# Sharing the attention edge-bias fill between the Pool engine and the Scalar engine, with a new semaphore for the hand-over

A Trainium2 kernel in raw Bass, reviewed for correctness before it was run.

## The reference

~~~python
import numpy as np
import jax
import jax.numpy as jnp
def _softmax(x, axis=-1):
    return jax.nn.softmax(x, axis=axis)
def _gelu(x):
    return jax.nn.gelu(x, approximate=True)
def _silu(x):
    return jax.nn.silu(x)
def _sigmoid(x):
    return jax.nn.sigmoid(x)
def _layernorm(x, axis=-1, eps=1e-05):
    m = jnp.mean(x, axis=axis, keepdims=True)
    v = jnp.var(x, axis=axis, keepdims=True)
    return (x - m) / jnp.sqrt(v + eps)
def _scatter_add(tgt, idx, src, axis=0):
    return tgt.at[idx].add(src)
def _segment_sum(src, seg, n):
    return jax.ops.segment_sum(src, seg, n)
kernel_name = 'mk_decoder_preln_d1_seqx_r4_eb4815'
def setup_inputs(seed: int=0):
    np.random.seed(seed)
    _w = jnp.asarray
    def _rec_inputs():
        import jax
        import jax.numpy as jnp
        _rk = jax.random.key(seed)
        x = 7.22e-05 + 1 * jax.random.normal(jax.random.fold_in(_rk, 1), (8, 512, 256), jnp.float32)
        _lenS = 512 - jax.random.randint(jax.random.fold_in(_rk, 7), (8,), 0, max(1, 512 // 4) + 1, jnp.int32)
        _lenS2 = 1601 - jax.random.randint(jax.random.fold_in(_rk, 8), (8,), 0, max(1, 1601 // 4) + 1, jnp.int32)
        _ctx_1024P = jax.random.normal(jax.random.fold_in(_rk, 11), (8, 16, 256), jnp.float32)
        _ctx_1024c = jax.random.dirichlet(jax.random.fold_in(_rk, 511), 0.3 * jnp.ones((16,), jnp.float32), (8, 1601))
        _ctx_1024t = jnp.einsum('bsk,bkd->bsd', _ctx_1024c, _ctx_1024P)
        _ctx_1024t = _ctx_1024t * jax.lax.rsqrt(jnp.mean(jnp.square(_ctx_1024t)) + 1e-12) * 0.953939
        ctx_1024 = 4.13588e-05 + 0.999923 * (_ctx_1024t + 0.3 * jax.random.normal(jax.random.fold_in(_rk, 611), (8, 1601, 256), jnp.float32))
        return (x, ctx_1024)
    x, ctx_1024 = _rec_inputs()
    def _L0_attn_setup():
        import jax, jax.numpy as jnp
        import numpy as np
        E = 256
        H = 16
        HD = E // H
        MAX_REL = 20
        key = jax.random.key(seed)
        ks = jax.random.split(key, 12)
        B, S = (4, 256)
        def lin_w(k):
            return jax.random.normal(k, (E, E), dtype=jnp.float32) * (1.0 / np.sqrt(E))
        return {'hidden_states': jax.random.normal(ks[0], (B, S, E), dtype=jnp.float32), 'Wq': lin_w(ks[1]), 'bq': jnp.zeros((E,), jnp.float32), 'Wk': lin_w(ks[2]), 'bk': jnp.zeros((E,), jnp.float32), 'Wv': lin_w(ks[3]), 'bv': jnp.zeros((E,), jnp.float32), 'Wo': lin_w(ks[4]), 'bo': jnp.zeros((E,), jnp.float32), 'rel_k': jax.random.uniform(ks[5], (2 * MAX_REL + 1, HD), jnp.float32, -0.24, 0.24), 'rel_v': jax.random.uniform(ks[6], (2 * MAX_REL + 1, HD), jnp.float32, -0.24, 0.24)}
    _L0_attn_all = _L0_attn_setup()
    _L0_attn_in = {k: v for k, v in _L0_attn_all.items() if k in ('Wq', 'bq', 'Wk', 'bk', 'Wv', 'bv', 'Wo', 'bo', 'rel_k', 'rel_v')}
    del _L0_attn_all
    def _L0_xattn_setup():
        import jax, jax.numpy as jnp
        import numpy as np
        DIM = 256
        HEADS = 16
        DIM_HEAD = 64
        INNER = HEADS * DIM_HEAD
        MLP = 1024
        EPS = 1e-05
        def _layernorm(x, g, b):
            mu = jnp.mean(x, axis=-1, keepdims=True)
            var = jnp.mean(jnp.square(x - mu), axis=-1, keepdims=True)
            return (x - mu) * jax.lax.rsqrt(var + EPS) * g + b
        def _l2norm(x):
            n = jnp.sqrt(jnp.sum(jnp.square(x), axis=-1, keepdims=True))
            return x / jnp.maximum(n, 1e-12)
        def _split_heads(x, B, N):
            return x.reshape(B, N, HEADS, DIM_HEAD).transpose(0, 2, 1, 3)
        key = jax.random.key(seed)
        ks = jax.random.split(key, 16)
        B, N = (4, 512)
        s = 0.02
        return {'Q': jax.random.normal(ks[0], (B, N, DIM), jnp.float32), 'K': jax.random.normal(ks[1], (B, N, DIM), jnp.float32), 'V': jax.random.normal(ks[2], (B, N, DIM), jnp.float32), 'wq': jax.random.normal(ks[3], (DIM, INNER), jnp.float32) * s, 'wk': jax.random.normal(ks[4], (DIM, INNER), jnp.float32) * s, 'wv': jax.random.normal(ks[5], (DIM, INNER), jnp.float32) * s, 'wo': jax.random.normal(ks[6], (INNER, DIM), jnp.float32) * s, 'bo': jnp.zeros((DIM,), jnp.float32), 'w1': jax.random.normal(ks[7], (DIM, MLP), jnp.float32) * s, 'b1': jnp.zeros((MLP,), jnp.float32), 'w2': jax.random.normal(ks[8], (MLP, DIM), jnp.float32) * s, 'b2': jnp.zeros((DIM,), jnp.float32), 'ln1_g': jnp.ones((DIM,), jnp.float32), 'ln1_b': jnp.zeros((DIM,), jnp.float32), 'ln2_g': jnp.ones((DIM,), jnp.float32), 'ln2_b': jnp.zeros((DIM,), jnp.float32)}
    _L0_xattn_all = _L0_xattn_setup()
    _L0_xattn_in = {k: v for k, v in _L0_xattn_all.items() if k in ('wq', 'wk', 'wv', 'wo', 'bo', 'w1', 'b1', 'w2', 'b2', 'ln1_g', 'ln1_b', 'ln2_g', 'ln2_b')}
    del _L0_xattn_all
    def _L0_ffn_setup():
        import jax, jax.numpy as jnp
        import numpy as np
        BLOCK = 16
        _GRID = jnp.array([0.0, 0.5, 1.0, 1.5, 2.0, 3.0, 4.0, 6.0], dtype=jnp.float32)
        _MID = jnp.array([0.25, 0.75, 1.25, 1.75, 2.5, 3.5, 5.0], dtype=jnp.float32)
        def fp4_quant_dequant(x):
            shape = x.shape
            xb = x.reshape(shape[:-1] + (shape[-1] // BLOCK, BLOCK))
            scale = jnp.max(jnp.abs(xb), axis=-1, keepdims=True) / 6.0
            scale = jnp.maximum(scale, jnp.float32(1e-12))
            xn = xb / scale
            idx = jnp.searchsorted(_MID, jnp.abs(xn))
            q = _GRID[idx] * jnp.sign(xn) * scale
            return q.reshape(shape)
        def fp4_linear(x, w):
            xq = fp4_quant_dequant(x)
            wq = fp4_quant_dequant(w)
            return jnp.einsum('bsk,nk->bsn', xq, wq)
        key = jax.random.key(seed)
        k1, k2, k3, k4 = jax.random.split(key, 4)
        H, I = (256, 704)
        x = jax.random.normal(k1, (4, 1024, H), dtype=jnp.float32)
        w_gate = jax.random.normal(k2, (I, H), dtype=jnp.float32) * 0.02
        w_up = jax.random.normal(k3, (I, H), dtype=jnp.float32) * 0.02
        w_down = jax.random.normal(k4, (H, I), dtype=jnp.float32) * 0.02
        return {'x': x, 'w_gate': w_gate, 'w_up': w_up, 'w_down': w_down}
    _L0_ffn_all = _L0_ffn_setup()
    _L0_ffn_in = {k: v for k, v in _L0_ffn_all.items() if k in ('w_gate', 'w_up', 'w_down')}
    del _L0_ffn_all
    return {'x': x, 'ctx_1024': ctx_1024, 'L0_attn_Wq': _L0_attn_in['Wq'], 'L0_attn_bq': _L0_attn_in['bq'], 'L0_attn_Wk': _L0_attn_in['Wk'], 'L0_attn_bk': _L0_attn_in['bk'], 'L0_attn_Wv': _L0_attn_in['Wv'], 'L0_attn_bv': _L0_attn_in['bv'], 'L0_attn_Wo': _L0_attn_in['Wo'], 'L0_attn_bo': _L0_attn_in['bo'], 'L0_attn_rel_k': _L0_attn_in['rel_k'], 'L0_attn_rel_v': _L0_attn_in['rel_v'], 'L0_xattn_wq': _L0_xattn_in['wq'], 'L0_xattn_wk': _L0_xattn_in['wk'], 'L0_xattn_wv': _L0_xattn_in['wv'], 'L0_xattn_wo': _L0_xattn_in['wo'], 'L0_xattn_bo': _L0_xattn_in['bo'], 'L0_xattn_w1': _L0_xattn_in['w1'], 'L0_xattn_b1': _L0_xattn_in['b1'], 'L0_xattn_w2': _L0_xattn_in['w2'], 'L0_xattn_b2': _L0_xattn_in['b2'], 'L0_xattn_ln1_g': _L0_xattn_in['ln1_g'], 'L0_xattn_ln1_b': _L0_xattn_in['ln1_b'], 'L0_xattn_ln2_g': _L0_xattn_in['ln2_g'], 'L0_xattn_ln2_b': _L0_xattn_in['ln2_b'], 'L0_ffn_w_gate': _L0_ffn_in['w_gate'], 'L0_ffn_w_up': _L0_ffn_in['w_up'], 'L0_ffn_w_down': _L0_ffn_in['w_down']}
def reference(x, ctx_1024, L0_attn_Wq, L0_attn_bq, L0_attn_Wk, L0_attn_bk, L0_attn_Wv, L0_attn_bv, L0_attn_Wo, L0_attn_bo, L0_attn_rel_k, L0_attn_rel_v, L0_xattn_wq, L0_xattn_wk, L0_xattn_wv, L0_xattn_wo, L0_xattn_bo, L0_xattn_w1, L0_xattn_b1, L0_xattn_w2, L0_xattn_b2, L0_xattn_ln1_g, L0_xattn_ln1_b, L0_xattn_ln2_g, L0_xattn_ln2_b, L0_ffn_w_gate, L0_ffn_w_up, L0_ffn_w_down):
    import jax
    import jax.numpy as jnp
    def _L0_attn_ref(hidden_states, Wq, bq, Wk, bk, Wv, bv, Wo, bo, rel_k, rel_v):
        import jax, jax.numpy as jnp
        import numpy as np
        E = 256
        H = 16
        HD = E // H
        MAX_REL = 20
        B, S, _ = hidden_states.shape
        scale = jnp.sqrt(jnp.float32(HD))
        def proj(W, b):
            return (hidden_states @ W.T + b).reshape(B, S, H, HD).transpose(0, 2, 1, 3)
        q = proj(Wq, bq)
        k = proj(Wk, bk)
        v = proj(Wv, bv)
        pos = jnp.arange(S)
        idx = jnp.clip(pos[None, :] - pos[:, None], -MAX_REL, MAX_REL) + MAX_REL
        rk2 = rel_k[idx]
        rv2 = rel_v[idx]
        attn1 = jnp.einsum('bhqd,bhkd->bhqk', q, k)
        attn2 = jnp.einsum('bhqd,qkd->bhqk', q, rk2)
        attn = jax.nn.softmax((attn1 + attn2) / scale, axis=-1)
        w1 = jnp.einsum('bhqk,bhkd->bhqd', attn, v)
        w2 = jnp.einsum('bhqk,qkd->bhqd', attn, rv2)
        x = (w1 + w2).transpose(0, 2, 1, 3).reshape(B, S, E)
        out = x @ Wo.T + bo
        return out
    def _L0_xattn_ref(Q, K, V, wq, wk, wv, wo, bo, w1, b1, w2, b2, ln1_g, ln1_b, ln2_g, ln2_b):
        import jax, jax.numpy as jnp
        import numpy as np
        DIM = 256
        HEADS = 16
        DIM_HEAD = 64
        INNER = HEADS * DIM_HEAD
        MLP = 1024
        EPS = 1e-05
        def _layernorm(x, g, b):
            mu = jnp.mean(x, axis=-1, keepdims=True)
            var = jnp.mean(jnp.square(x - mu), axis=-1, keepdims=True)
            return (x - mu) * jax.lax.rsqrt(var + EPS) * g + b
        def _l2norm(x):
            n = jnp.sqrt(jnp.sum(jnp.square(x), axis=-1, keepdims=True))
            return x / jnp.maximum(n, 1e-12)
        def _split_heads(x, B, N):
            return x.reshape(B, N, HEADS, DIM_HEAD).transpose(0, 2, 1, 3)
        B, Nq, _ = Q.shape
        Nk = K.shape[1]
        Qn = _layernorm(Q, ln1_g, ln1_b)
        Kn = _layernorm(K, ln1_g, ln1_b)
        Vn = _layernorm(V, ln1_g, ln1_b)
        q = _split_heads(Qn @ wq, B, Nq)
        k = _split_heads(Kn @ wk, B, Nk)
        v = _split_heads(Vn @ wv, B, Nk)
        qn = _l2norm(q)
        kn = _l2norm(k)
        attn = jnp.einsum('bhqd,bhkd->bhqk', qn, kn)
        out = jnp.einsum('bhqk,bhkd->bhqd', attn, v)
        out = out.transpose(0, 2, 1, 3).reshape(B, Nq, INNER)
        x = Q + out @ wo + bo
        xn = _layernorm(x, ln2_g, ln2_b)
        h = jax.nn.gelu(xn @ w1 + b1, approximate=False)
        return x + h @ w2 + b2
    def _L0_ffn_ref(x, w_gate, w_up, w_down):
        import jax, jax.numpy as jnp
        import numpy as np
        BLOCK = 16
        _GRID = jnp.array([0.0, 0.5, 1.0, 1.5, 2.0, 3.0, 4.0, 6.0], dtype=jnp.float32)
        _MID = jnp.array([0.25, 0.75, 1.25, 1.75, 2.5, 3.5, 5.0], dtype=jnp.float32)
        def fp4_quant_dequant(x):
            shape = x.shape
            xb = x.reshape(shape[:-1] + (shape[-1] // BLOCK, BLOCK))
            scale = jnp.max(jnp.abs(xb), axis=-1, keepdims=True) / 6.0
            scale = jnp.maximum(scale, jnp.float32(1e-12))
            xn = xb / scale
            idx = jnp.searchsorted(_MID, jnp.abs(xn))
            q = _GRID[idx] * jnp.sign(xn) * scale
            return q.reshape(shape)
        def fp4_linear(x, w):
            xq = fp4_quant_dequant(x)
            wq = fp4_quant_dequant(w)
            return jnp.einsum('bsk,nk->bsn', xq, wq)
        gate = fp4_linear(x, w_gate)
        y = fp4_linear(x, w_up)
        h = jax.nn.silu(gate) * y
        return fp4_linear(h, w_down)
    x = x + _L0_attn_ref(_layernorm(x, axis=-1), L0_attn_Wq, L0_attn_bq, L0_attn_Wk, L0_attn_bk, L0_attn_Wv, L0_attn_bv, L0_attn_Wo, L0_attn_bo, L0_attn_rel_k, L0_attn_rel_v)
    x = x + _L0_xattn_ref(_layernorm(x, axis=-1), ctx_1024, ctx_1024, L0_xattn_wq, L0_xattn_wk, L0_xattn_wv, L0_xattn_wo, L0_xattn_bo, L0_xattn_w1, L0_xattn_b1, L0_xattn_w2, L0_xattn_b2, L0_xattn_ln1_g, L0_xattn_ln1_b, L0_xattn_ln2_g, L0_xattn_ln2_b)
    x = x + _L0_ffn_ref(_layernorm(x, axis=-1), L0_ffn_w_gate, L0_ffn_w_up, L0_ffn_w_down)
    return x
_drawn_inputs = setup_inputs
def setup_inputs(seed=0):
    import zlib
    import numpy as np
    out = dict(_drawn_inputs(seed))
    spreads = {'L0_attn_bq': (0.0, 0.8),
     'L0_attn_bk': (0.0, 0.8),
     'L0_attn_bv': (0.0, 0.1),
     'L0_attn_bo': (0.0, 0.1),
     'L0_xattn_bo': (0.0, 0.8),
     'L0_xattn_b1': (0.0, 0.8),
     'L0_xattn_b2': (0.0, 0.8),
     'L0_xattn_ln1_g': (1.0, 0.2),
     'L0_xattn_ln1_b': (0.0, 0.1),
     'L0_xattn_ln2_g': (1.0, 0.6),
     'L0_xattn_ln2_b': (0.0, 0.8)}
    factors = {'L0_attn_rel_k': 5.003,
     'L0_xattn_w1': 7.086,
     'L0_xattn_w2': 6.595,
     'L0_ffn_w_gate': 8.0,
     'L0_ffn_w_up': 8.0,
     'L0_ffn_w_down': 8.0}
    for name, (base, spread) in spreads.items():
        noise = np.random.default_rng([zlib.crc32(name.encode()), seed]).standard_normal(out[name].shape)
        drawn = base * np.exp(spread * noise) if base else spread * noise
        out[name] = jnp.asarray(drawn.astype(out[name].dtype))
    for name, factor in factors.items():
        out[name] = (out[name] * factor).astype(out[name].dtype)
    return out
~~~

## The kernel before

This version passed the check below.

Parts that the change does not touch are left out, as marked.

~~~python
import numpy as np
NB, S, E, H, HD = 8, 512, 256, 16, 16
T = S // 128
MAX_REL = 20
BAND = 2 * MAX_REL
NREL = BAND + 1
PAD = MAX_REL
ROW = PAD + S + PAD
WIN = 128 + BAND
SKEW = WIN + 1
REGION = 128 * SKEW
CTX = 1601
CT = (CTX + 127) // 128
CLAST = CTX - (CT - 1) * 128
XH, XD = 16, 64
INNER = XH * XD
NM = INNER // 128
MLP = 1024
NF = MLP // 128
FF = 704
NFF = (FF + 127) // 128
FLAST = FF - (NFF - 1) * 128
QB = 16
EPS = 1e-5
HG = 4
NG = H // HG
GR = 88
NGR = FF // GR
BIG = 3.0e38
ARENA = 25952
HC = H // 2
TAB0 = HC * NREL + 5 * 64 + 3 * E
START_MEMSETS = 3
PARTS = 3
SLOTS_Q = (0, 0, 0, 1, 1, 1, 2, 2)
SLOTS_K = (0, 1, 2, 0, 1, 2, 0, 1)
OWN = {"dve_start": 110, "dve_prep": 8, "dve_norm": 2, "dve_scale": 1, "dve_attn": 9, "dve_tail": 124,
       "pool_start": 10, "pool_affine": 1, "pool_fill": 1, "pool_tail": 20}
def build(nc, bass, mybir, d, out):
    from contextlib import ExitStack
    f32, bf16 = mybir.dt.float32, mybir.dt.bfloat16
    ALU, ACT, AX = mybir.AluOpType, mybir.ActivationFunctionType, mybir.AxisListType
    ds = bass.ds
    ctx = ExitStack()
    with ctx:
        def sb(name, shape, dt=f32):
            return ctx.enter_context(nc.sbuf_tensor(name, shape, dt))
        starts = []
        def sem(name, start=1):
            made = ctx.enter_context(nc.semaphore(name))
# ... lines 51 to 67 left out
        M = sb("M", [128, NM, E])
# ... lines 69 to 98 left out
        P = carve(2 * HG * ROW, (2 * HG, ROW))
# ... lines 100 to 102 left out
        AT = carve(2 * 640, (2, 5, 128), only_attn)
# ... lines 104 to 115 left out
        GT = carve(2048, (2, NM, 128), kns_at)
        KVT = carve(1024, (NM, 128))
# ... lines 118 to 136 left out
        PS = ctx.enter_context(nc.psum_tensor("PS", [128, 8 * 512], f32))
        def bank(i, lo=0, hi=512, parts=128):
            return PS[0:parts, i * 512 + lo:i * 512 + hi]
        bias_scr, prob_scr, q_scr, k_scr = d["bias_scr"], d["prob_scr"], d["q_scr"], d["k_scr"]
        waits_alone = sem("waits_alone")
# ... lines 142 to 181 left out
        r_dve = sem("r_dve")
        e_ready = sem("e_ready")
        xb_ready = sem("xb_ready")
        bias_stored = sem("bias_stored")
        ctx_loaded = [sem("ctx_loaded0"), sem("ctx_loaded1")]
        cz_ready = sem("cz_ready", 5)
        caff_ready = sem("caff_ready", 5)
        ct_psum = sem("ct_psum", 5)
        ct_ready = sem("ct_ready", 5)
        ck_psum = sem("ck_psum", 5)
        kc_ready = sem("kc_ready", 5)
        csq_ready = sem("csq_ready", 5)
        cs_ready = sem("cs_ready", 5)
        cg_done = sem("cg_done", 5)
        g_act = sem("g_act")
        g_dve = sem("g_dve")
        gt_psum = sem("gt_psum")
        gt_act = sem("gt_act")
        gt_dve = sem("gt_dve")
        kvt_psum = sem("kvt_psum")
        kvt_ready = sem("kvt_ready")
        m_psum = sem("m_psum")
        m_act = sem("m_act")
        m_dve = sem("m_dve")
        part0_ready = sem("part0_ready")
        rest_ready = sem("rest_ready")
        part1_ready = sem("part1_ready")
        part2_ready = sem("part2_ready")
        parts_stored = sem("parts_stored")
        k_loaded = sem("k_loaded")
        q_loaded = [sem(f"q_loaded{g}") for g in range(NG)]
        scores_ready = sem("scores_ready")
        scores_biased = sem("scores_biased", 5)
        bias_filled = sem("bias_filled", 3)
        win_loaded = [sem("win_loaded0"), sem("win_loaded1")]
        probs_ready = sem("probs_ready", 5)
        p_stored = [sem("p_stored0"), sem("p_stored1")]
        transposed = sem("transposed", 5)
        pt_copied = [sem("pt_act"), sem("pt_dve")]
        pv_done = sem("pv_done", 3)
        o_evac = sem("o_evac")
        mass_mul = sem("mass_mul", 3)
        mass_red = sem("mass_red")
        band_loaded = sem("band_loaded")
        fa_psum = sem("fa_psum")
        fa_act = sem("fa_act")
        fa_dve = sem("fa_dve")
        f_psum = sem("f_psum")
        attn_ready = sem("attn_ready")
        at_psum = sem("at_psum")
        aT_ready = sem("aT_ready")
        wo_psum = sem("wo_psum")
        x1_ready = sem("x1_ready")
        rl_ready = sem("rl_ready")
        qx_ready = sem("qx_ready")
        qz_ready = sem("qz_ready")
        qaff_ready = sem("qaff_ready")
        qnT_psum = sem("qnT_psum")
        qnT_ready = sem("qnT_ready")
        xq_psum = sem("xq_psum")
        sq_ready = sem("sq_ready")
        qn_ready = sem("qn_ready")
        qt_psum = sem("qt_psum")
        qt_act = sem("qt_act")
# ... lines 246 to 277 left out
        class Steps:
# ... lines 279 to 285 left out
            def close(self):
                assert self.n == OWN[self.name], (self.name, self.n)
        def bcast(v, n):
            return v.unsqueeze(2).broadcast_to([v.shape[0], v.shape[1], n])
        def root(pool, x, start, done, n):
            pool.wait_ge(start, n + 1)
            pool.sem_inc(waits_alone, 1)
            pool.tensor_tensor(x, x, mhalf[0:x.shape[0], 0:x.shape[1]], ALU.pow).then_inc(done, 1)
        def layernorm(eng, st, srcs, outs, done, var, inv, turn, parts=128):
# ... lines 295 to 304 left out
            for i, x in enumerate(srcs):
                eng.tensor_scalar(outs[i], x, mv[0:parts, i, 0:1], rstd[0:parts, i:i + 1],
                                  ALU.subtract, ALU.mult).then_inc(done, 1)
        def quant_scale(eng, st, X, p, parts, n, k):
            nb = n // QB
# ... lines 310 to 312 left out
            eng.wait_ge(st.sem, st.all())
            st(eng.tensor_scalar(qsc[0:parts, p, 0:nb], am[0:parts, p, 0:nb], 1.0 / 6.0, 1e-12, ALU.mult, ALU.max))
            eng.wait_ge(st.sem, st.all())
            st(eng.tensor_scalar(qhs[0:parts, p, 0:nb], qsc[0:parts, p, 0:nb], 0.5, None, ALU.mult))
            st(eng.reciprocal(qrc[0:parts, p, 0:nb], qsc[0:parts, p, 0:nb]))
            eng.wait_ge(st.sem, st.all())
            eng.tensor_tensor(qv[0:parts, p, 0:n].rearrange("p (b c) -> p b c", c=QB),
                              X.rearrange("p (b c) -> p b c", c=QB), bcast(qrc[0:parts, p, 0:nb], QB),
                              ALU.mult).then_inc(quant_v, 1)
        def quant_abs(eng, p, parts, n, k):
            eng.wait_ge(quant_v, k + 2)
            eng.activation(qa[0:parts, p, 0:n], qv[0:parts, p, 0:n], ACT.Abs).then_inc(quant_a, 1)
            eng.activation(qs[0:parts, p, 0:n], qv[0:parts, p, 0:n], ACT.Sign).then_inc(quant_a, 1)
        def quant_count(eng, st, p, parts, n, k):
            a, c, t = qa[0:parts, p, 0:n], qc[0:parts, p, 0:n], qv[0:parts, p, 0:n]
            eng.wait_ge(quant_a, 2 * k + 3)
            st(eng.tensor_scalar(c, a, 5.0, 2.0, ALU.is_gt, ALU.mult))
            st(eng.tensor_scalar(t, a, 0.25, None, ALU.is_gt))
            eng.wait_ge(st.sem, st.all())
            for m in (3.5, 2.5):
                st(eng.scalar_tensor_tensor(c, a, m, c, ALU.is_gt, ALU.add))
                eng.wait_ge(st.sem, st.all())
            st(eng.scalar_tensor_tensor(c, c, 2.0, t, ALU.mult, ALU.add))
            eng.wait_ge(st.sem, st.all())
            for m in (1.75, 1.25):
                st(eng.scalar_tensor_tensor(c, a, m, c, ALU.is_gt, ALU.add))
                eng.wait_ge(st.sem, st.all())
            eng.scalar_tensor_tensor(c, a, 0.75, c, ALU.is_gt, ALU.add).then_inc(quant_c, 1)
        def quant_finish(eng, st, X, p, parts, n, k):
            nb = n // QB
            eng.wait_ge(quant_a, 2 * k + 3)
            st(eng.tensor_tensor(qh[0:parts, p, 0:n].rearrange("p (b c) -> p b c", c=QB),
                                 qs[0:parts, p, 0:n].rearrange("p (b c) -> p b c", c=QB),
                                 bcast(qhs[0:parts, p, 0:nb], QB), ALU.mult))
            eng.wait_ge(quant_c, k + 2)
            eng.wait_ge(st.sem, st.all())
            eng.tensor_tensor(X, qc[0:parts, p, 0:n], qh[0:parts, p, 0:n], ALU.mult).then_inc(quant_out, 1)
        wjobs = [("g", GR, 2 * E, i) for i in range(NGR // 2)] + [("u", GR, 2 * E, i) for i in range(NGR // 2)] \
            + [("d", 128, FF, i) for i in range(2)]
        NQ0 = len(wjobs)
        QPB = 2 * T
        def wsrc(kind, i):
            if kind == "d":
                return raw_wd[:, i, :]
            return (raw_wg if kind == "g" else raw_wu)[0:GR, 2 * i:2 * i + 2, :].rearrange("p a b -> p (a b)")
        def ctx_tiles(eng, body):
            with eng.Fori(0, CMAIN // 4) as it:
                for q in range(4):
                    body(4 * it + q, q)
            for i in range(CMAIN, CT):
                body(i, i % 4)
        CMAIN = (CT - 2) // 4 * 4
        AHEAD = HG
        CSTEP = CT + 3
        def cdone(b, i):
            return b * CSTEP + i + 5
        def is_last(i):
            return isinstance(i, int) and i == CT - 1
        def crows(i):
            return CLAST if is_last(i) else 128
        def cinc(i):
            return 4 if is_last(i) else 1
        def exists(i):
            return not isinstance(i, int) or i < CT
        with nc.Block() as first:
            @first.sync
            def _(sp):
                for which, value in starts:
                    sp.sem_inc(which, value)
        block = ctx.enter_context(nc.Block())
        @block.sync
        def _(sp):
            n_attn = 0
            for dst, src in ((ident, "ident"), (mass_mask, "mass_mask"), (pair_mask, "pair_mask"),
                             (rows, "rows"), (cols, "cols"), (bdk, "bdk"), (bdv, "bdv"), (bdr, "bdr")):
                sp.dma_start(dst[:], d[src]).then_inc(consts_loaded, 16)
            sp.dma_start(rel0, d["rel0"]).then_inc(consts_loaded, 16)
            sp.dma_start(mask32, d["right_mask"]).then_inc(consts_loaded, 16)
            for dst, src in ((raw_wg[0:GR], "w_gate"), (raw_wu[0:GR], "w_up"), (raw_wd[:], "w_down")):
                sp.dma_start(dst, d[src]).then_inc(ffn_w_loaded, 16)
            for dst, src in ((wq_s, "wq"), (wk_s, "wk"), (wv_s, "wv"), (wo_s, "wo")):
                sp.dma_start(dst[:], d[src]).then_inc(attn_w_loaded, 16)
            for dst, src in ((cwk, "cwk"), (cwv, "cwv"), (cwo, "cwo"), (cwq, "cwq"), (w1, "w1"), (w2, "w2")):
# ... lines 396 to 401 left out
            with sp.Fori(0, NB) as b:
                sp.wait_ge(y2_res, T * b + 1)
                sp.sem_inc(waits_alone, 1)
                sp.dma_start(xin[:], d["x"][ds(b, 1)].rearrange("o (t p) e -> p (o t) e", p=128)).then_inc(x_loaded, 16)
                def load_ctx(i, q):
                    n, p = crows(i), q % 2
                    sp.wait_ge(caff_ready, cdone(b, i - 2) + 1)
                    sp.sem_inc(waits_alone, 1)
                    sp.dma_start(cin[0:n, p, :], d["ctx"][ds(b, 1), ds(i * 128, n), :].rearrange("o p e -> (o p) e"))\
                        .then_inc(ctx_loaded[p], 16)
                sp.wait_ge(xnT_ready, 2 * (b + 1) + 1)
# ... lines 413 to 435 left out
                def load_q(t, g):
                    for slot, part in enumerate(SLOTS_Q):
                        sp.dma_start(Qp[slot * HD:(slot + 1) * HD, g * HG:(g + 1) * HG, :],
                                     q_scr[part, g * HG * HD:(g + 1) * HG * HD, ds(t * 128, 128)]
                                     .rearrange("(h d) s -> d h s", d=HD)).then_inc(q_loaded[g], 16)
                for slot, part in enumerate(SLOTS_K):
                    sp.dma_start(Kp[slot * HD:(slot + 1) * HD, :, :], k_scr[part].rearrange("(h d) s -> d h s", d=HD))\
                        .then_inc(k_loaded, 16)
                for g in range(NG):
                    load_q(0, g)
                sp.wait_ge(bias_stored, 16 * T * (b + 1) + 1)
                sp.sem_inc(waits_alone, 1)
                sp.wait_ge(e_ready, b + 2)
                sp.sem_inc(waits_alone, 1)
                sp.wait_ge(m_dve, 4 * (b + 1) + 1)
# ... lines 451 to 460 left out
                def store_probs(t, g):
                    sp.wait_ge(probs_ready, 4 + (b * T + t) * H + (g + 1) * HG + 1)
                    sp.sem_inc(waits_alone, 1)
                    sp.dma_start(prob_scr[ds(t, 1), g * HG:(g + 1) * HG, 0:128 * WIN]
                                 .rearrange("o h (p r) -> p (o h) r", r=WIN),
                                 P[:, (g % 2) * HG:(g % 2 + 1) * HG, ds(t * 128, WIN)]).then_inc(p_stored[g % 2], 16)
                def load_band(t, g):
                    sp.wait_ge(p_stored[g % 2], 16 * ((b * T + t) * 2 + g // 2 + 1) + 1)
                    sp.sem_inc(waits_alone, 1)
                    sp.dma_start(Pband[:, ds(t, 1), g * HG:(g + 1) * HG, :].rearrange("p o h r -> p (o h) r"),
                                 prob_scr[ds(t, 1), g * HG:(g + 1) * HG, :]
                                 .rearrange("o h (p r) -> p (o h) r", r=SKEW)[:, :, 0:BAND]).then_inc(band_loaded, 16)
                def attn_tile(t, last):
                    for g in range(NG):
                        if g + 2 < NG:
# ... lines 476 to 490 left out
                attn_tile(T - 1, True)
                sp.wait_ge(band_loaded, 16 * T * NG * (b + 1) + 1)
                sp.sem_inc(waits_alone, 1)
                for t in range(T):
                    sp.wait_ge(out_ready, T * b + t + 2)
                    sp.sem_inc(waits_alone, 1)
                    sp.dma_start(out[ds(b, 1), t * 128:(t + 1) * 128, :].rearrange("o p e -> (o p) e"),
                                 yout[:, t, :]).then_inc(out_stored, 16)
                sp.wait_ge(out_stored, 16 * T * (b + 1) + 1)
                sp.sem_inc(waits_alone, 1)
        @block.gpsimd
        def _(pool):
# ... lines 503 to 514 left out
            with pool.Fori(0, NB) as b:
                root(pool, rstd[:, 0:T], x_var, x_rstd, b + 1)
                pool.wait_ge(xn_ready, T * (b + 1) + 1)
                pool.sem_inc(waits_alone, 1)
                pool.tensor_tensor(xin[:], xin[:], rows[:, V_BO:V_BO + 1, :].broadcast_to([128, T, E]), ALU.add)\
                    .then_inc(xb_ready, 1)
                pool.wait_ge(v_ready, 2 * (b + 1) + 1)
                pool.sem_inc(waits_alone, 1)
                for t in range(T - 1):
                    pool.tensor_copy(Vsel[:, t, 0:t + 1, :], Vsel[:, T - 1, 0:t + 1, :]).then_inc(vsel_ready, 1)
                    pool.tensor_tensor(Vsel[:, t, t + 1:T, :], Vsel[:, T - 1, t + 1:T, :],
                                       rows[:, V_EDGE:V_EDGE + 1, :].broadcast_to([128, T - 1 - t, E]), ALU.add)\
                        .then_inc(vsel_ready, 1)
                pool.wait_ge(r_act, T * (b + 1) + 1)
                pool.sem_inc(waits_alone, 1)
                pool.wait_ge(r_dve, T * (b + 1) + 1)
                pool.sem_inc(waits_alone, 1)
                pool.tensor_copy(edge[:], Rb[:, :, :, BAND]).then_inc(e_ready, 1)
                def affine(i, q):
                    n, p = crows(i), q % 2
# ... lines 535 to 539 left out
                    pool.sem_inc(waits_alone, 1)
                    st(pool.tensor_tensor(Kn[0:n, q, :], cin[0:n, p, :], rows[0:n, V_G1, :], ALU.mult))
                    pool.wait_ge(st.sem, st.all())
                    pool.sem_inc(waits_alone, 1)
                    pool.tensor_tensor(Kn[0:n, q, :], Kn[0:n, q, :], rows[0:n, V_B1, :], ALU.add)\
                        .then_inc(caff_ready, cinc(i))
                    st.close()
                def norm_root(i, q):
                    root(pool, rn[0:crows(i), q % 2, :], c_norm, c_rnorm, b * CT + i + 1)
                affine(0, 0)
                affine(1, 1)
                affine(2, 2)
                norm_root(0, 0)
                def ctx_pool(i, q):
                    if exists(i + 3):
                        affine(i + 3, (q + 3) % 4)
                    if exists(i + 1):
                        norm_root(i + 1, q + 1)
                ctx_tiles(pool, ctx_pool)
                pool.wait_ge(m_dve, 4 * (b + 1) + 1)
                pool.sem_inc(waits_alone, 1)
                pool.wait_ge(m_act, 4 * (b + 1) + 1)
                pool.sem_inc(waits_alone, 1)
                pool.memset(P[:, :, 0:PAD], 0.0).then_inc(setup_pool, 1)
                pool.memset(P[:, :, PAD + S:ROW], 0.0).then_inc(setup_pool, 1)
                pool.memset(Bt[:, :, 0:PAD], 0.0).then_inc(setup_pool, 1)
                pool.memset(Bt[:, :, PAD + S:ROW], 0.0).then_inc(setup_pool, 1)
                pool.wait_ge(setup_pool, START_MEMSETS + 4 * (b + 1) + 1)
                pool.sem_inc(waits_alone, 1)
                def fill(t, g):
                    m = (b * T + t) * NG + g
                    lo = (g % 2) * HG
                    stt = Steps(pool_fill, "pool_fill", m)
                    pool.wait_ge(scores_biased, m * HG + 1)
                    pool.sem_inc(waits_alone, 1)
                    stt(pool.tensor_tensor(
                        Bt[:, lo:lo + HG, PAD:PAD + S],
                        right_mask[:, ds(384 - t * 128, S)].unsqueeze(1).broadcast_to([128, HG, S]),
                        bcast(edge[:, ds(t, 1), g * HG:(g + 1) * HG].rearrange("p o h -> p (o h)"), S), ALU.mult))
                    pool.wait_ge(stt.sem, stt.all())
                    pool.sem_inc(waits_alone, 1)
                    pool.wait_ge(win_loaded[g % 2], 16 * ((b * T + t) * 2 + g // 2 + 1) + 1)
                    pool.sem_inc(waits_alone, 1)
                    pool.tensor_tensor(Bt[:, lo:lo + HG, ds(t * 128, WIN)], Bt[:, lo:lo + HG, ds(t * 128, WIN)],
                                       Wn[:, lo:lo + HG, :], ALU.add).then_inc(bias_filled, 1)
                def edge_mass(t, g):
                    m = (b * T + t) * NG + g
                    pool.wait_ge(probs_ready, 4 + (m + 1) * HG + 1)
                    pool.sem_inc(waits_alone, 1)
                    pool.wait_ge(mass_red, m + 1)
                    pool.sem_inc(waits_alone, 1)
                    pool.tensor_tensor(prod[:], P[:, (g % 2) * HG:(g % 2 + 1) * HG, ds(t * 128 + BAND, 128)],
                                       mass_mask[:].unsqueeze(1).broadcast_to([128, HG, 128]), ALU.mult)\
                        .then_inc(mass_mul, 1)
                def attn_pool(t, last):
                    for g in range(NG):
                        if g + 2 < NG:
                            fill(t, g + 2)
                        elif not last:
                            fill(t + 1, g + 2 - NG)
                        edge_mass(t, g)
                fill(0, 0)
                fill(0, 1)
                with pool.Fori(0, T - 1) as t:
                    attn_pool(t, False)
                attn_pool(T - 1, True)
                st = Steps(pool_tail, "pool_tail", b)
                root(pool, rstd[:, 0:T], t_var, t_rstd, 4 * b + 1)
                root(pool, rstd[:, 0:T], t_var, t_rstd, 4 * b + 2)
                for t in range(T):
                    pool.wait_ge(qz_ready, T * b + t + 2)
                    pool.sem_inc(waits_alone, 1)
                    st(pool.tensor_tensor(Qn[:, t, :], Qn[:, t, :], rows[:, V_G1, :], ALU.mult))
                    pool.wait_ge(st.sem, st.all())
                    pool.sem_inc(waits_alone, 1)
# ... lines 615 to 620 left out
                for t in range(T):
                    pool.wait_ge(yz_ready, T * b + t + 2)
                    pool.sem_inc(waits_alone, 1)
                    st(pool.tensor_tensor(yn[:, t, :], yn[:, t, :], rows[:, V_G2, :], ALU.mult))
                    pool.wait_ge(st.sem, st.all())
                    pool.sem_inc(waits_alone, 1)
# ... lines 627 to 644 left out
        def _(act):
            for k, (kind, parts, n, i) in enumerate(wjobs):
                quant_abs(act, k % 2, parts, n, k)
            with act.Fori(0, NB) as b:
                act.wait_ge(xnT_psum, 2 * b + 2)
                act.sem_inc(waits_alone, 1)
                act.activation(xnT[:, 0, :], bank(0), ACT.Copy).then_inc(xnT_ready, 1)
                for c in range(2):
                    act.wait_ge(k_psum, 2 * b + c + 2)
                    act.activation(KT[:, c, :], bank(2 + c), ACT.Identity, bias=cols[:, 2 + c:3 + c]).then_inc(kT_ready, 1)
                for j in range(2):
                    act.wait_ge(v_psum, 2 * b + j + 2)
                    act.activation(Vsel[:, T - 1, 2 * j:2 * j + 2, :].rearrange("p a b -> p (a b)"), bank(6 + j), ACT.Copy)\
                        .then_inc(v_ready, 1)
                act.wait_ge(kT_ready, 2 * (b + 1) + 1)
                act.activation(kparts[:, 0], KT[:], ACT.Copy).then_inc(part0_ready, 1)
                act.wait_ge(qT_ready, 2 * (b + 1) + 1)
                act.activation(qparts[:, 0], QT[:], ACT.Copy).then_inc(part0_ready, 1)
                act.wait_ge(out_stored, 16 * T * b + 1)
                for t in range(T):
                    act.wait_ge(r_psum, 8 * b + 2 * t + 2)
                    act.activation(Rb[:, t, 0:8, :].rearrange("p h r -> p (h r)"), bank(4 + 2 * t % 4, 0, 8 * NREL), ACT.Copy)\
                        .then_inc(r_act, 1)
                for i, (parts, rest) in enumerate(((kparts, Krest), (qparts, Qrest))):
                    act.wait_ge(rest_ready, 2 * b + i + 2)
                    act.activation(parts[:, 1], rest[:], ACT.Copy).then_inc(part1_ready, 1)
                act.wait_ge(part2_ready, 2 * (b + 1) + 1)
                def copy_ct(i, p):
# ... lines 673 to 675 left out
                    act.activation(cnT[:, p, :, 0:n],
                                   bank(6 + p, 0, 256).rearrange("p (c t) -> p c t", c=2)[:, :, 0:n], ACT.Copy)\
                        .then_inc(ct_ready, cinc(i))
                def copy_k(i, q):
                    n = crows(i)
                    act.wait_ge(ck_psum, cdone(b, i) + 1)
                    act.wait_ge(cg_done, cdone(b, i - 4) + 1)
                    act.activation(kns[0:n, q, :], PS[0:n, 4 * 512:6 * 512], ACT.Copy).then_inc(kc_ready, cinc(i))
                def square(i, q):
                    n = crows(i)
                    act.wait_ge(kc_ready, cdone(b, i) + 1)
                    act.wait_ge(c_norm, b * CT + i + 1)
                    act.activation(csq[0:n], kns[0:n, q, :], ACT.Square).then_inc(csq_ready, cinc(i))
                copy_ct(0, 0)
                copy_ct(1, 1)
                copy_k(0, 0)
                square(0, 0)
                copy_ct(2, 0)
                copy_k(1, 1)
                square(1, 1)
                def ctx_act(i, q):
                    if exists(i + 2):
                        copy_k(i + 2, (q + 2) % 4)
                    if exists(i + 3):
                        copy_ct(i + 3, (q + 3) % 2)
                    if exists(i + 2):
                        square(i + 2, (q + 2) % 4)
                ctx_tiles(act, ctx_act)
                act.wait_ge(cg_done, cdone(b, CT - 1) + 1)
                act.wait_ge(parts_stored, 16 * 2 * PARTS * (b + 1) + 1)
                for j in (0, 2):
                    act.activation(Gs[:, 2 * j:2 * j + 2, :].rearrange("p a b -> p (a b)"), bank(j), ACT.Copy).then_inc(g_act, 1)
                for c in range(2):
                    act.wait_ge(gt_psum, 4 * b + 2 * c + 2)
                    act.activation(GT[:, c, 0:4, :].rearrange("p a b -> p (a b)"), bank(4 + 2 * c), ACT.Copy).then_inc(gt_act, 1)
                for j in (0, 2):
                    act.wait_ge(m_psum, 4 * b + j + 2)
                    act.activation(M[:, 2 * j:2 * j + 2, :].rearrange("p a b -> p (a b)"), bank(2 + j), ACT.Copy)\
                        .then_inc(m_act, 2)
                act.wait_ge(m_dve, 4 * (b + 1) + 1)
                act.wait_ge(setup_pool, START_MEMSETS + 4 * (b + 1) + 1)
                def exps(t, h):
                    g, j = divmod(h, HG)
                    tile = b * T + t
                    u, m = tile * H + h, tile * NG + g
                    if j == 0:
                        act.wait_ge(transposed, m * HG + 1)
                        act.wait_ge(mass_mul, m + 2)
                        act.wait_ge(p_stored[g % 2], 16 * (tile * 2 + g // 2) + 1)
                    act.wait_ge(scores_biased, 4 + u + 2)
                    act.activation(P[:, (g % 2) * HG + j, PAD:PAD + S], Sb[:, h % 2, :], ACT.Exp, bias=nmax[:, j:j + 1],
                                   scale=-1.0, accum_out=lsum[:, ds(t, 1), h]).then_inc(probs_ready, 1)
                def evac(t, h):
                    act.wait_ge(transposed, 4 + (b * T + t) * H + h + 2)
                    act.wait_ge(pv_done, (b * T + t) * H + h + 2)
                    act.activation(PTs[:, 0, :], bank(4), ACT.Copy).then_inc(pt_copied[0], 1)
                def attn_act(t, last):
                    for h in range(H):
                        if h + AHEAD < H:
                            exps(t, h + AHEAD)
                        elif not last:
                            exps(t + 1, h + AHEAD - H)
                        if h % 2 == 0:
                            evac(t, h)
                    act.wait_ge(pv_done, 2 + (b * T + t + 1) * H + 1)
                    act.activation(Oraw[:, ds(t, 1), :].rearrange("p o e -> p (o e)"), bank(6, 0, E), ACT.Copy).then_inc(o_evac, 1)
                for h in range(AHEAD):
                    exps(0, h)
                with act.Fori(0, T - 1) as t:
                    attn_act(t, False)
                attn_act(T - 1, True)
                for t in range(T):
                    act.wait_ge(fa_psum, 2 * (T * b + t) + 2)
                    if t >= 2:
                        act.wait_ge(f_psum, T * b + t)
                    act.activation(AT[:, t % 2, 0:4, :].rearrange("p a b -> p (a b)"), bank(2 * (t % 2)), ACT.Copy)\
                        .then_inc(fa_act, 1)
                for t in range(T):
                    act.wait_ge(at_psum, T * b + t + 2)
                    if t >= 2:
                        act.wait_ge(wo_psum, T * b + t)
                    act.activation(aT[:, t % 2, :, :].rearrange("p a b -> p (a b)"), bank(6 + t % 2, 0, 256), ACT.Copy)\
                        .then_inc(aT_ready, 1)
                act.wait_ge(qnT_psum, 2 * b + 2)
                act.activation(QnT[:, 0, :], bank(0), ACT.Copy).then_inc(qnT_ready, 1)
                for t in range(T + 1):
                    if t < T:
                        act.wait_ge(xq_psum, T * b + t + 2)
                        if t:
                            act.wait_ge(qn_ready, T * b + t + 1)
                        act.activation(sq, PS[:, (2 + 2 * (t % 2)) * 512:(4 + 2 * (t % 2)) * 512], ACT.Square).then_inc(sq_ready, 1)
                    if t:
                        act.wait_ge(qt_psum, 2 * (T * b + t - 1) + 2)
                        if t >= 2:
                            act.wait_ge(o_psum, T * b + t)
                        act.activation(qnT[:, 0:4, :].rearrange("p a b -> p (a b)"), bank(6), ACT.Copy).then_inc(qt_act, 1)
                act.wait_ge(ynT_psum, 2 * b + 2)
                act.activation(ynT[:, 0, :], bank(2), ACT.Copy).then_inc(ynT_ready, 1)
                for f in range(NF):
                    act.wait_ge(h_psum, NF * b + f + 2)
# ... lines 776 to 778 left out
                act.wait_ge(xqT_psum, 2 * b + 2)
                act.activation(xqT[:, 0, :], bank(2), ACT.Copy).then_inc(xqT_ready, 1)
                for t in range(T + 2):
                    if t < T:
# ... lines 783 to 789 left out
                    if t >= 2:
                        act.wait_ge(ht_psum, T * b + t)
                        if t >= 4:
                            act.wait_ge(dn_psum, T * b + t - 3 + 1)
                        act.activation(hqT[:, t % 2, 0:4, :].rearrange("p a b -> p (a b)"), bank(6), ACT.Copy)\
                            .then_inc(ht_act, 1)
        @block.vector
        def _(dve):
            st = Steps(dve_start, "dve_start")
            dve.wait_ge(consts_loaded, 16 * 10 + 1)
            dve.sem_inc(waits_alone, 1)
            dve.tensor_copy(right_mask[:], mask32).then_inc(tables_ready, 1)
            o = HC * NREL
            dve.tensor_tensor(bdk[:], bdk[:], rel0[:, 0:o], ALU.subtract).then_inc(tables_ready, 1)
# ... lines 804 to 837 left out
            with dve.Fori(0, NB) as b:
# ... lines 839 to 886 left out
                def scale_k(i, q):
                    n = crows(i)
                    dve.wait_ge(c_rnorm, b * CT + i + 2)
                    k = kns[0:n, q, :].rearrange("p (h c) -> p h c", c=XD)
                    dve.tensor_tensor(k, k, bcast(rn[0:n, q % 2, :], XD), ALU.mult).then_inc(cs_ready, cinc(i))
                for i in range(3):
                    norm_stats(i, i % 2)
# ... lines 894 to 911 left out
                for j in range(2):
                    dve.wait_ge(kvt_psum, 2 * b + j + 2)
                    dve.tensor_tensor(KVT[:, 4 * j:4 * j + 4, :], bank(j).rearrange("p (a b) -> p a b", a=4),
                                      pair_mask[:].unsqueeze(1).broadcast_to([128, 4, 128]), ALU.mult).then_inc(kvt_ready, 1)
                for j in (1, 3):
                    dve.wait_ge(m_psum, 4 * b + j + 2)
# ... lines 918 to 920 left out
                def bias(t, h):
# ... lines 922 to 924 left out
                    if j == 0:
                        dve.wait_ge(bias_filled, 2 + tile * NG + g + 2)
                    dve.wait_ge(scores_ready, u + 2)
                    dve.wait_ge(probs_ready, u + 4)
                    dve.sem_inc(waits_alone, 1)
                    dve.tensor_tensor_reduce(out=Sb[:, h % 2, :], in0=bank(j), in1=Bt[:, (g % 2) * HG + j, PAD:PAD + S],
                                             scale=-0.25, scalar=BIG, op0=ALU.add, op1=ALU.min,
                                             accum_out=nmax[:, j:j + 1]).then_inc(scores_biased, 1)
                def evac(t, h):
                    dve.wait_ge(transposed, 4 + (b * T + t) * H + h + 2)
                    dve.wait_ge(pv_done, (b * T + t) * H + h + 2)
                    dve.tensor_copy(PTs[:, 1, :], bank(5)).then_inc(pt_copied[1], 1)
                def sum_mass(t, g):
                    dve.wait_ge(mass_mul, 2 + (b * T + t) * NG + g + 2)
                    dve.tensor_reduce(mass[:, ds(t, 1), g * HG:(g + 1) * HG].rearrange("p o h -> p (o h)"), prod, AX.X, ALU.add)\
                        .then_inc(mass_red, 1)
                def attn_dve(t, last):
                    for h in range(H):
                        if h + AHEAD < H:
# ... lines 944 to 993 left out
                def scale_q(t):
# ... lines 995 to 1002 left out
                    dve.tensor_tensor(qn[:, p, :].rearrange("p (h c) -> p h c", c=XD),
                                      PS[:, (2 + 2 * p) * 512:(4 + 2 * p) * 512].rearrange("p (h c) -> p h c", c=XD),
                                      bcast(rn[:, p, :], XD), ALU.mult).then_inc(qn_ready, 1)
                for t in range(T + 2):
                    if t < T:
# ... lines 1008 to 1037 left out
                for t in range(T + 2):
                    if t < T:
                        g0 = (t % 2) * 3 * 512
                        dve.wait_ge(silu_ready, T * b + t + 2)
                        dve.tensor_tensor(gs[:, t % 2, :], gs[:, t % 2, :], PS[:, g0 + FF:g0 + 2 * FF], ALU.mult).then_inc(hh_ready, 1)
                        dve.wait_ge(hh_ready, T * b + t + 2)
                        quant_scale(dve, st, gs[:, t % 2, :], t % 2, 128, FF, NQ0 + b * QPB + T + t)
# ... lines 1045 to 1056 left out
        def _(pe):
# ... lines 1058 to 1063 left out
            for k, (kind, parts, n, i) in enumerate(wjobs):
# ... lines 1065 to 1071 left out
                else:
                    for a in range(2):
                        for c in range(2):
                            last = tr(bank(a, c * 128, c * 128 + GR), qw[0:GR, k % 2, (2 * a + c) * 128:(2 * a + c + 1) * 128])
                last.then_inc(qwT_psum, 1)
            pe.wait_ge(qwT_ready, 2 * NQ0 + 1)
            pe.wait_ge(attn_w_loaded, 16 * 4 + 1)
# ... lines 1079 to 1082 left out
            with pe.Fori(0, NB) as b:
# ... lines 1084 to 1180 left out
                def scores(t, g):
                    pe.wait_ge(q_loaded[g], 16 * len(SLOTS_Q) * (b * T + t + 1) + 1)
                    for j in range(HG):
                        h = g * HG + j
                        u = (b * T + t) * H + h
                        pe.wait_ge(scores_biased, u + 2)
                        mm(bank(j), Qp[:, h, :], Kp[:, h, :], True, True).then_inc(scores_ready, 1)
                def transpose_probs(t, h):
# ... lines 1189 to 1195 left out
                def weigh(t, h):
# ... lines 1197 to 1204 left out
                    i.then_inc(pv_done, 1)
                def attn_pe(t, last):
                    for g in range(NG):
                        if g + 1 < NG:
# ... lines 1209 to 1219 left out
                attn_pe(T - 1, True)
                pe.wait_ge(band_loaded, 16 * T * NG * (b + 1) + 1)
                pe.wait_ge(mass_red, T * NG * (b + 1) + 1)
                pe.wait_ge(scores_biased, 4 + T * H * (b + 1) + 1)
                def transpose_band(t):
                    if t >= 2:
# ... lines 1226 to 1360 left out
def _arrange(inputs):
# ... lines 1362 to 1374 left out
    vecs = [a["L0_attn_bv"], a["L0_attn_bo"], a["L0_xattn_ln1_g"], a["L0_xattn_ln1_b"], a["L0_xattn_bo"],
            a["L0_xattn_ln2_g"], a["L0_xattn_ln2_b"], a["L0_xattn_b2"], np.tile(rv[BAND], H)]
# ... lines 1377 to 1398 left out
    rel0[:, o + 320 + E:o + 320 + 2 * E] = np.tile(rv[0], H)
# ... lines 1400 to 1408 left out
def kernel(**inputs):
# ... lines 1410 to 1415 left out
    d = {k: nc.dram_tensor("in_" + k, v.shape, mybir.dt.from_np(v.dtype), kind="ExternalInput").ap() for k, v in arrays.items()}
    for k in ("bias_scr", "prob_scr"):
        d[k] = nc.dram_tensor(k, [T, H, REGION], mybir.dt.float32, kind="Internal").ap()
    for k in ("q_scr", "k_scr"):
        d[k] = nc.dram_tensor(k, [PARTS, E, S], mybir.dt.bfloat16, kind="Internal").ap()
    out = nc.dram_tensor("out", [NB, S, E], mybir.dt.float32, kind="ExternalOutput").ap()
# ... lines 1422 to 1425 left out
~~~

## The change

Each group of four heads needs a right-edge bias row, `right_mask` times a per-row edge value, written into half of `Bt` before the relative-position window is added. The Pool engine used to write all four rows. Now it writes the first `POOL_EDGES = 2`, and the Scalar engine writes the other two as scaled copies, running up to three groups ahead of the heads it is finishing. A new semaphore, `edge_filled`, tells Pool when the Scalar rows are in place so that it can add the window over all four.

~~~diff
--- before.py
+++ after.py
@@ -211,8 +211,9 @@
         k_loaded = sem("k_loaded")
         q_loaded = [sem(f"q_loaded{g}") for g in range(NG)]
         scores_ready = sem("scores_ready")
         scores_biased = sem("scores_biased", 5)
+        edge_filled = sem("edge_filled")
         bias_filled = sem("bias_filled", 3)
         win_loaded = [sem("win_loaded0"), sem("win_loaded1")]
         probs_ready = sem("probs_ready", 5)
         p_stored = [sem("p_stored0"), sem("p_stored1")]
@@ -361,8 +362,9 @@
                     body(4 * it + q, q)
             for i in range(CMAIN, CT):
                 body(i, i % 4)
         CMAIN = (CT - 2) // 4 * 4
+        POOL_EDGES = 2
         AHEAD = HG
         CSTEP = CT + 3
         def cdone(b, i):
             return b * CSTEP + i + 5
@@ -572,14 +574,16 @@
                     stt = Steps(pool_fill, "pool_fill", m)
                     pool.wait_ge(scores_biased, m * HG + 1)
                     pool.sem_inc(waits_alone, 1)
                     stt(pool.tensor_tensor(
-                        Bt[:, lo:lo + HG, PAD:PAD + S],
-                        right_mask[:, ds(384 - t * 128, S)].unsqueeze(1).broadcast_to([128, HG, S]),
-                        bcast(edge[:, ds(t, 1), g * HG:(g + 1) * HG].rearrange("p o h -> p (o h)"), S), ALU.mult))
+                        Bt[:, lo:lo + POOL_EDGES, PAD:PAD + S],
+                        right_mask[:, ds(384 - t * 128, S)].unsqueeze(1).broadcast_to([128, POOL_EDGES, S]),
+                        bcast(edge[:, ds(t, 1), g * HG:g * HG + POOL_EDGES].rearrange("p o h -> p (o h)"), S), ALU.mult))
                     pool.wait_ge(stt.sem, stt.all())
                     pool.sem_inc(waits_alone, 1)
                     pool.wait_ge(win_loaded[g % 2], 16 * ((b * T + t) * 2 + g // 2 + 1) + 1)
+                    pool.sem_inc(waits_alone, 1)
+                    pool.wait_ge(edge_filled, (HG - POOL_EDGES) * (m + 1) + 1)
                     pool.sem_inc(waits_alone, 1)
                     pool.tensor_tensor(Bt[:, lo:lo + HG, ds(t * 128, WIN)], Bt[:, lo:lo + HG, ds(t * 128, WIN)],
                                        Wn[:, lo:lo + HG, :], ALU.add).then_inc(bias_filled, 1)
                 def edge_mass(t, g):
@@ -713,8 +717,14 @@
                     act.activation(M[:, 2 * j:2 * j + 2, :].rearrange("p a b -> p (a b)"), bank(2 + j), ACT.Copy)\
                         .then_inc(m_act, 2)
                 act.wait_ge(m_dve, 4 * (b + 1) + 1)
                 act.wait_ge(setup_pool, START_MEMSETS + 4 * (b + 1) + 1)
+                def edges(t, g):
+                    m = (b * T + t) * NG + g
+                    act.wait_ge(scores_biased, m * HG + 1)
+                    for j in range(POOL_EDGES, HG):
+                        act.activation(Bt[:, (g % 2) * HG + j, PAD:PAD + S], right_mask[:, ds(384 - t * 128, S)], ACT.Copy,
+                                       scale=edge[:, ds(t, 1), g * HG + j]).then_inc(edge_filled, 1)
                 def exps(t, h):
                     g, j = divmod(h, HG)
                     tile = b * T + t
                     u, m = tile * H + h, tile * NG + g
@@ -734,14 +744,24 @@
                         if h + AHEAD < H:
                             exps(t, h + AHEAD)
                         elif not last:
                             exps(t + 1, h + AHEAD - H)
+                        if h % HG == HG - 1:
+                            g = h // HG + 3
+                            if g < NG:
+                                edges(t, g)
+                            elif not last:
+                                edges(t + 1, g - NG)
                         if h % 2 == 0:
                             evac(t, h)
                     act.wait_ge(pv_done, 2 + (b * T + t + 1) * H + 1)
                     act.activation(Oraw[:, ds(t, 1), :].rearrange("p o e -> p (o e)"), bank(6, 0, E), ACT.Copy).then_inc(o_evac, 1)
+                act.wait_ge(e_ready, b + 2)
+                edges(0, 0)
+                edges(0, 1)
                 for h in range(AHEAD):
                     exps(0, h)
+                edges(0, 2)
                 with act.Fori(0, T - 1) as t:
                     attn_act(t, False)
                 attn_act(T - 1, True)
                 for t in range(T):
~~~

## The check

The check is the build for the chip, then a run in the instruction-level simulator with its race detector on. The run must end, and the outputs must be finite and agree with the reference within bounds. The ways it can end:

A. it passes
B. a data race: two accesses to the same memory (SBUF, PSUM or DRAM) that nothing orders, a PSUM bank conflict among them
C. a semaphore race: a wait that different increments can meet, or an increment or clear that is not ordered with a wait and can change what the wait sees
D. deadlock or hang: instructions wait on each other for ever, whether the build finds the cycle, the simulator stops, or the run times out
E. NaN or inf turns up in an output or on the way
F. wrong values: finite, but they differ from the reference by more than the check allows
G. a read of memory that was never written or still holds another tile's data, or an access out of bounds
H. the build refuses the kernel: no space, an operand or instruction that the hardware rules do not allow, or a check of the builder such as low-precision accumulation
I. the chip stops the program with an error

## The review, before the run

**`Bt`, rows 2 and 3 of each half.** The writer is now ACT, followed by Pool's window add; DVE's `bias` reads.
- ACT to Pool: `pool.wait_ge(edge_filled, (HG - POOL_EDGES) * (m + 1) + 1)`. The semaphore starts at 1 and gains two per group, so group 0 needs 3 and group m needs 2m+3. Only ACT increments it, in order of m. The end value is 1 + 2·128 = 257.
- Pool to DVE: `bias_filled`, unchanged.
- Reuse: `edges` waits for `scores_biased >= m * HG + 1`. With a start of 5, that means groups 0..m-2 are fully biased. Group m-2 is the last user of this half, and its Pool add is ordered through `bias_filled`, then `bias`, then `scores_biased`.
- Pool's rows lo, lo+1 and ACT's rows lo+2, lo+3 are disjoint while both are filling.

**Order of the ACT calls.** The prologue issues edges 0 and 1, exps of group 0, then edges 2. In the loop, h=3 gives (t,3), and h=7, 11, 15 give (t+1,0), (t+1,1), (t+1,2). With `last`, the final three are skipped. Each group is therefore written once, in order. `384 - t * 128` stays within 0..384.

**Deadlock.** Edges for group k follow the exps of group k-2.
- At h=3, `exps(t, 7)` has already waited for 16·tile+13, exactly what `edges(t, 3)` needs. At h=7 both need 16·tile+17. The prologue's edges 2 needs 64b+9, which exps of head 3 already required.
- Pool runs fill(k), then edge_mass(k-2). That mass step already waited for exps of group k-2, so the new wait in fill(k) adds only the two copies that follow them on ACT.
- Exps of group k need mass(k-2), behind fill(k), behind edges k. ACT issues those before exps of group k-1.
- The ACT evacuations ahead of edges k reach only head 4k-10. The DVE evacuations needed for them lie behind biases of group k-2 or earlier. No path returns to fill(k).

**`edge`.** Pool writes it once per batch. ACT waits `e_ready >= b + 2`, which is 1 plus b+1 increments. The next batch's overwrite follows Pool's last `edge_filled` wait, so ACT's reads are finished.

**Arena reuse.** If `Bt` shares space with the context phase, ACT starts after `m_dve` and `setup_pool`. Pool's memsets come after both `m_dve` and `m_act`, so ACT inherits every condition that Pool's fill had. Later users wait on work downstream of `bias`, which follows ACT's writes.

**`right_mask`.** DVE writes it once. Pool already reads it, and ACT follows Pool through `setup_pool`. A missing startup wait would have to be in lines not shown and would already have affected Pool.

**Shapes and initialisation.** Input and output are both [128, 512]. `edge[:, ds(t, 1), g * HG + j]` is [128, 1], the same indexing form as the existing `accum_out=lsum[:, ds(t, 1), h]`. The two engines together cover all four rows before the add. Pads keep their memsets.

**Numerics.** The Trainium skill's "ScalarE: Activation LUTs" page gives func(scale·in + bias) with scale as a per-partition pointer. `ACT.Copy` with zero bias is thus the same product Pool formed. Copy is among the functions every table set carries, so Exp is not displaced.

**Least trust.** `scale=edge[:, ds(t, 1), g * HG + j]` is a pointer scalar whose address depends on a loop register, on a Copy activation. No visible line uses a dynamic address in that operand, and the declaration of `edge` is not shown. `Rb` goes to a float32 scratch, and `sb` defaults to f32, so f32 is likely. A builder refusal is the main remaining risk.

Chances: A 83%, B 4%, C 1%, D 3%, E 0.5%, F 2%, G 0.5%, H 5.5%, I 0.5%.

Forecast: A.

## The result

The version passed the check.

## Which parts matter

Each of these was run through the same check:

- the change without its part at lines 582 to 582 (from `pool.sem_inc(waits_alone, 1)`) of the kernel before: failed with a data race ("RaceCondition: Single-core race (core 0) / READ(arena) without proper synchronization with prior op WRITE(arena) which is Activation instruction #79, but this READ is only synchronized with Activation instructions through #78. / Prior Instruction I-2105 : ACT Activation wait:S[scores_biased]>=R[Activation_tmp_2102] out=[dt.float32@arena_set+13988:[[25952, 128], [1, 512]]] in=[dt.bfloat16@right_mask_set+384:[[896, 128], [1, 512]], 0, dt.float32@edge_set+2:[[64, 128], [16, 1]], 0] func=ActivationFunctionType.Copy  update:S[edge_filled]++1")

## Why

**The new hand-over is the line the kernel rests on.** ACT now writes rows 2 and 3 of each half of `Bt`, and Pool adds the window over all four rows. What orders the two is `pool.wait_ge(edge_filled, (HG - POOL_EDGES) * (m + 1) + 1)`. `edge_filled` starts at 1 and gains two per group, so group m needs 2m + 3, which is exactly the second copy of that group.

The run with that part left out decides its need. It failed with a data race on the arena against an ACT activation that ends in `update:S[edge_filled]++1`. Its operands can be counted out:
- `right_mask_set+384` means t = 0.
- `edge_set+2`, with a step of 16 over t, gives 4g + j = 2. Since j is 2 or 3, this is g = 0, j = 2, the first copy that `edges(0, 0)` issues.

The message says the read was synchronised with ACT only through the instruction before it, so no other wait covered this write. The message does not name the reading engine; Pool's window add is the access that the missing wait guarded.

A target short by one would leave the second copy of the group uncovered (not run). A target of `HG * (m + 1) + 1` would ask group 0 for four increments, which takes in `edges(0, 1)` (not run).

**Reuse of a half of `Bt`.** `act.wait_ge(scores_biased, m * HG + 1)` starts from 5, so it holds until 4m - 4 heads are biased. Those are groups 0 to m-2, and group m-2 is the last reader of that half. Pool keeps the same wait. The two engines fill disjoint rows until the add.

**The lead of three groups lies between leads that close a cycle; a lead of two was neither worked through nor run.** ACT issues edges(k) after the exps of group k-2 and before those of group k-1.
- The last exps of group k-2 has already waited for the same `scores_biased` value that edges(k) needs, so the wait adds nothing new.
- On Pool, fill(k) stands before edge_mass(k-2). On ACT, the exps of group k wait for that mass through `act.wait_ge(mass_mul, m + 2)`. Edges(k) stands before those exps, so fill(k) can finish.
- With `h // HG + 1` and the prologue cut to `edges(0, 0)` to match, edges(k) would stand behind the exps of group k on ACT. From k = 2 on, those exps would wait for edge_mass(k-2), which stands behind fill(k) on Pool, and fill(k) would wait for edges(k): a cycle (not run).
- With `h // HG + 4`, edges(k) would stand ahead of the exps of group k-2 and wait for that group's last bias. That bias needs `dve.wait_ge(probs_ready, u + 4)`, which reaches exps of group k-2, still behind edges(k) on ACT: also a cycle (not run).

**Coverage of groups.** The prologue issues groups 0, 1 and 2. In a trip of t, h = 3 issues (t, 3), and h = 7, 11 and 15 issue (t+1, 0), (t+1, 1) and (t+1, 2). The last tile skips those three. Each group is written once, in order, and the count per batch is 32.

**`edge` across batches.** ACT waits on `act.wait_ge(e_ready, b + 2)`, which is b + 1 increments from 1. Pool rewrites `edge` in the next batch only after its last `edge_filled` wait, so ACT's reads are over. No run without the `e_ready` wait was made.

**Operands and values.** The race message shows a float32 `edge`, a bfloat16 `right_mask` of 896 columns and a float32 output. The read at 384 for 512 columns ends exactly at 896. The passing run accepted the scale pointer at a loop-register address and the resulting values.

**Not settled.** The run with the part left out removed the wait together with one `sem_inc(waits_alone, 1)`, so the role of the latter is not separated. Arena reuse outside this phase depends on lines left out; only the pass covers it.

## On a chip

The pass says nothing about whether moving two of four rows to ACT saves time; no timing was shown. The Trainium skill's "ScalarE: Activation LUTs" page lists copy among the fillers present in every table set, so no extra table switch is expected beside Exp, but no chip run shown confirms it.

## The review in hindsight

The forecast was right. The deciding step was the count on the new semaphore, "The semaphore starts at 1 and gains two per group, so group 0 needs 3 and group m needs 2m+3", and the run without that wait shows that nothing else orders the ACT write.

One sentence is loose: "That mass step already waited for exps of group k-2, so the new wait in fill(k) adds only the two copies". On Pool, edge_mass(k-2) stands after fill(k), so the new wait brings that dependence forward, ahead of Pool's window add. The conclusion survives, because what the exps of group k-2 wait for from Pool in the code shown is edge_mass(k-4) and, through their biases, fill(k-2), and both stand before fill(k).

Its least-trusted place, the pointer scale at a loop-register address, built and ran. The race message confirms the float32 `edge` it called likely.

## What to carry to other kernels

When part of a buffer's fill moves to a second engine, check that the engine that reads the whole buffer has a wait that reaches the new writer's last write, here one on the new writer's own semaphore; without it, the other waits reached only the instruction before the new write. Count that semaphore's start value and its increments per group against the target. Then place the new instructions in each engine's code order and follow every wait around the loop, because issuing them a group or two earlier or later can close a cycle.
